# A change to a kernel

A Trainium2 kernel in Tile for eight cores. Each change is traced through the code before it is run; then its result is given, and at the end why.

## The inputs

From the reference program:

~~~python
kernel_name = 'mk_vit_tower_d1_tok_img768_r4_baa32f'
~~~

The reference program's inputs, by name, type and shape, before any split over the cores:

~~~text
x: bfloat16 [128, 3, 64, 64]
L0_tok_W: bfloat16 [192, 768]
L0_tok_b: bfloat16 [192]
L0_attn_W_attn: bfloat16 [192, 576]
L0_attn_b_attn: bfloat16 [576]
L0_attn_W_proj: bfloat16 [192, 192]
L0_attn_b_proj: bfloat16 [192]
L0_ffn_norm_scale: bfloat16 [192]
L0_ffn_gate_w: bfloat16 [16, 192]
L0_ffn_gate_b: bfloat16 [16]
L0_ffn_mlp1_w: bfloat16 [16, 768, 192]
L0_ffn_mlp1_b: bfloat16 [16, 768]
L0_ffn_mlp2_w: bfloat16 [16, 192, 384]
L0_ffn_mlp2_b: bfloat16 [16, 192]
~~~

## The kernel

This version passes the check below. Parts that the changes do not touch are left out, as marked.

~~~python
import math
from contextlib import ExitStack
import numpy as np
import ml_dtypes
from concourse import mybir
from concourse.masks import make_identity
ACT = mybir.ActivationFunctionType
ALU = mybir.AluOpType
F32 = mybir.dt.float32
BF = mybir.dt.bfloat16
AX = mybir.AxisListType
NH, HD, T, C, E = 12, 16, 16, 192, 16
EPS = 1e-5
ALPHA = 1.702
GLU_CAP = ALPHA * 7.0 / (1.0 + math.exp(-ALPHA * 7.0))
PR1 = 15.0
PRE1 = 5.0
EMB1 = 0.5
READY1 = 0.0
def input_shard_spec():
    ranks = ("core_a", "core_b", "hbm")
# ... lines 22 to 28 stand in the diff
    parts = {}
    sel = np.zeros((128, 128), np.float32)
    for p in range(128):
        sel[p, (p // 16) * 16:(p // 16) * 16 + 16] = 1.0
    parts["bd"] = sel
    qm = np.zeros((128, 96), np.float32)
    for p in range(96):
        qm[p, (p // 16) * 16:(p // 16) * 16 + 16] = 1.0
    parts["qm"] = qm
    cl = np.zeros((128, 96), np.float32)
    cr = np.zeros((128, 16), np.float32)
    for j in range(16):
        cl[j, j::16] = 1.0
        cr[j, j + 1:] = -1e30
    parts["cl"] = cl
    parts["cr"] = cr
    inv = 1.0 / 10000.0 ** (np.arange(0, HD, 2, dtype=np.float32) / HD)
    fr = np.arange(T, dtype=np.float32)[:, None] * inv[None, :]
    sin = np.repeat(np.sin(fr), 2, axis=-1)
    sin[:, 0::2] *= -1.0
    st = np.zeros((128, 2, 16), np.float32)
# ... lines 50 to 52 left out
    parts["sin"] = st.reshape(128, 32)
    offs, cols, o = {}, [], 0
    for k, v in parts.items():
        offs[k] = (o, o + v.shape[1])
        o += v.shape[1]
        cols.append(v)
    cos = _cos_table().view(np.uint16)
    offs["cos"] = (o, o + cos.shape[1])
    return offs, np.concatenate([np.concatenate(cols, axis=1).astype(ml_dtypes.bfloat16).view(np.uint16), cos], axis=1)
def _cos_table():
    inv = 1.0 / 10000.0 ** (np.arange(0, HD, 2, dtype=np.float32) / HD)
    fr = np.arange(T, dtype=np.float32)[:, None] * inv[None, :]
    cos = np.repeat(np.cos(fr), 2, axis=-1)
    ct = np.zeros((128, 2, 16), np.float32)
# ... lines 67 to 69 left out
    return ct.reshape(128, 32).astype(np.float32)
class Bank:
    def __init__(self, make, prev):
        self.make, self.prev, self.ops, self.tile = make, prev, [], None
    def get(self):
        if self.tile is None:
            self.tile = self.make()
        return self.tile
class Plan:
    LAT = 0.2
    def __init__(self):
        self.ops, self.last, self.wr, self.rd = [], {}, {}, {}
        self.xn = []
        self.fillers, self.warm, self.warm_at, self.cols = [], True, 5.0, {}
# ... lines 84 to 88 left out
    def op(self, eng, dur, fn, r=(), w=(), pr=0.0, ready=0.0, after=(), cols=None):
        i = len(self.ops)
        if cols is not None:
            self.cols[i] = cols
        deps = set(after)
        for k in r:
            deps.update(self.wr.get(k, ()))
            self.rd.setdefault(k, []).append(i)
        for k in w:
            deps.update(self.rd.get(k, ()))
            deps.update(self.wr.get(k, ()))
            self.wr.setdefault(k, []).append(i)
        for k in list(r) + list(w):
            b = k[0] if isinstance(k, tuple) else k
            if isinstance(b, Bank):
                if b.prev is not None:
                    deps.update(b.prev.ops)
                b.ops.append(i)
        deps.discard(i)
        self.ops.append((eng, dur, fn, sorted(deps), pr, ready))
        return i
    def run(self):
# ... lines 111 to 118 left out
        free, cand, order, fin, win = {}, {}, [], {}, []
        for i in range(n):
            if not left[i]:
                cand.setdefault(self.ops[i][0], []).append(i)
        for _ in range(n):
            best = None
            for e, lst in cand.items():
                if not lst:
                    continue
                f = free.get(e, 0.0)
                s0 = min(max(f, rt[i]) for i in lst)
                now = [i for i in lst if max(f, rt[i]) <= s0 + 1e-9]
                c = min(now, key=lambda i: (self.ops[i][4], i))
                st = max(f, rt[c])
                for i in lst:
                    if self.ops[i][4] < self.ops[c][4] and max(f, rt[i]) < st + 0.75 * self.ops[c][1]:
# ... lines 135 to 139 left out
            dur = self.ops[c][1]
            if e == "PE":
                if self.warm and st > self.warm_at and self.ops[c][4] < 19:
# ... lines 143 to 150 left out
                for fn, first, last, lat in self.fillers:
                    if k and c != last and (0.0 if first is None else fin.get(first, 1e9)) + lat <= f0 + 1e-6 and last not in fin:
                        order.append((f0, (fn, k)))
                        win.append((st, 128 * k))
# ... lines 155 to 157 left out
                win.append((st, self.cols.get(c, 300 * dur)))
            end = st + dur
            fin[c] = end
            free[e] = end
            order.append((st, c))
            for u in users[c]:
                same = self.ops[u][0] == e
                lat = (0.13 if e == "DVE" else 0.06 if e == "ACT" else 0.0) if same else self.LAT
                rt[u] = max(rt[u], end + lat)
                left[u] -= 1
                if not left[u]:
                    cand.setdefault(self.ops[u][0], []).append(u)
        for _, c in order:
            if isinstance(c, tuple):
                c[0](c[1])
            else:
                self.ops[c][2]()
def kernel(tc, ins, outs):
    nc = tc.nc
# ... lines 177 to 183 stand in the diff
        tc.sbuf_pool(name="act", bufs=1) as ap,
        tc.sbuf_pool(name="moe", bufs=1) as mp,
# ... lines 186 to 192 stand in the diff
        cc = stack.enter_context(tc.collective(
            replica_groups=[list(range(8))], shared_outs=[W1[:, :, :, j, :] for j in range(2)] + [W2[:], og[0][:], og[1][:]], sems=6))
        P = Plan()
        V, A_, G, T_ = nc.vector, nc.scalar, nc.gpsimd, nc.tensor
        def bank(tag, shape, dt=F32):
            return P.rot(tag, lambda: pp.tile(shape, dt, name="ps_" + tag, tag=tag))
        def ring(nm, n, bufs, shape, dt=BF):
            tag = f"{nm}{n % bufs}"
            return P.rot(tag, lambda: mp.tile(shape, dt, name=tag, tag=tag))
        act = lambda n: 0.055 + n / 1200
        dvp = lambda n: 0.065 + n / 960
        dv2 = lambda n: 0.07 + n / 1920
        dv4 = lambda n: 0.065 + n / 3840
        pool2 = lambda n: 0.05 + n / 460
        x_sb = [cp.tile([96, 2, 512], BF, name=f"x_sb{u}") for u in range(2)]
        cbt = cp.tile([128, cb.shape[1]], mybir.dt.uint16, name="cbt")
        wk = cp.tile([96, 2, 768], BF, name="wk")
        ident = cp.tile([128, 128], BF, name="ident")
        tokb = cp.tile([1, 192], BF, name="tokb")
        w1n = cp.tile([128, 2, 6, 192], BF, name="w1n")
        w2n = cp.tile([96, 2, 2, 384], BF, name="w2n")
        wat = cp.tile([97, 2, 576], BF, name="wat")
# ... lines 215 to 223 stand in the diff
        eps2 = cp.tile([128, 1], F32, name="eps2")
# ... lines 225 to 238 stand in the diff
        sinT = K["sin"].rearrange("p (a t) -> p a t", a=2)
        rows = (96, 97)
        order = [2 * r + j for j in range(2) for r in range(8)]
        row = lambda name: ins[name][:].rearrange("(a c) -> a c", a=1)
        sp, aq, gq = nc.sync, nc.scalar, nc.gpsimd
        def load(key, eng, dst, src_, ready):
            P.op({id(sp): "SP", id(aq): "ACT", id(gq): "POOL"}[id(eng)], 0.01, lambda: eng.dma_start(out=dst, in_=src_), w=[key + "@"], pr=-5)
            P.op("X" + key, 0.0, lambda: None, r=[key + "@"], w=[key], ready=ready)
        xs = ins["x"][:, :, :, :].rearrange("(u k b) c h w -> u k (b c h w)", u=2, k=2)
        load("x0", sp, x_sb[0][:], xs[0].rearrange("k (q f) -> q k f", f=512), 2.5)
        load("wk", aq, wk[:], ins["L0_tok_W"][:, :].rearrange("(k p) f -> p k f", p=96), 3.4)
        load("tokb", sp, tokb[:], row("L0_tok_b"), 3.6)
        load("x1", sp, x_sb[1][:], xs[1].rearrange("k (q f) -> q k f", f=512), 4.0)
        load("w1n0", aq, w1n[:, 0], ins["L0_ffn_mlp1_w"][0].rearrange("(p t) h -> p t h", p=128), 4.9)
        load("b1n", sp, b1n[:], ins["L0_ffn_mlp1_b"][:, :], 5.0)
        load("wat", sp, wat[0:96], ins["L0_attn_W_attn"][:, :].rearrange("(k p) f -> p k f", p=96), 5.7)
        load("wab", sp, wat[96:97, 1, :], row("L0_attn_b_attn"), 5.8)
        load("w2n", sp, w2n[:], ins["L0_ffn_mlp2_w"][:, :, :].rearrange("j (k p) i -> p j k i", p=96), 6.7)
        load("cbt", sp, cbt[:], cb_d[:, :], 7.2)
        load("gwn", gq, gwn[:], ins["L0_ffn_gate_w"][:, :], 7.5)
        load("nsr", gq, nsr[:], row("L0_ffn_norm_scale"), 7.5)
# ... lines 260 to 270 stand in the diff
        P.op("DVE", 0.07, lambda: V.memset(eps1[:], EPS), w=["eps1"], pr=-5)
# ... lines 272 to 280 stand in the diff
        zz = cp.tile([128, 128], BF, name="zz")
        P.op("DVE", 0.07, lambda: V.memset(zz[:], 0.0), w=["zz"], pr=-9)
        def filler(tag):
            spare = bank(tag, [128, 128])
            def fill(k):
                for _ in range(k):
                    T_.matmul(spare.get()[:], zz[:], zz[:], start=True, stop=True)
            return fill
        def fill3(k):
            for _ in range(k):
                T_.matmul(h[0].get()[:, 256:384], zz[:], zz[:], start=False, stop=False, skip_group_check=True)
        fill1 = filler("acc1")
        h = [bank(f"acc{u}", [128, 512]) for u in range(2)]
        def tok_weights(c, pr):
            ps = bank(("A1", "B1", "T1")[c], [128, 2, 192], BF)
            def tr():
                for s in range(2):
                    for k in range(2):
                        T_.transpose(ps.get()[:, s, k * 96:(k + 1) * 96], wv[:, k, s, :, c], ident[0:96, 0:96])
            P.op("PE", 0.32, tr, r=["wk", "ident"], w=[ps], pr=pr)
            e, f, d = ("DVE", V.tensor_copy, dvp(384)) if c == 1 else ("ACT", A_.copy, act(384))
            P.op(e, d, lambda: f(out=wkT[:, 2 * c:2 * c + 2, :], in_=ps.get()[:]), r=[ps], w=["wkT"] if False else [("wkT", c)], pr=pr)
        def embed(u, pr):
            xv = x_sb[u][:].rearrange("p k (r w q) -> p k w r q", r=8, w=4, q=16)
            for k in range(2):
                ps = bank((f"T{u}", f"A{u}")[k], [128, 4, 96], BF)
                e, f, d = ("DVE", V, 0.2)
                P.op(e, d, lambda k=k, f=f: f.tensor_copy(out=xr[u][:, k].rearrange("p w (r q) -> p w r q", q=16), in_=xv[:, k]), r=[f"x{u}"], w=[f"xr{u}{k}"], pr=pr, ready=READY1 * u)
                def tr(k=k, ps=ps):
                    for w in range(4):
                        T_.transpose(ps.get()[:, w, :], xr[u][:, k, w, :], ident[0:96, 0:96])
                P.op("PE", 0.32, tr, r=[f"xr{u}{k}", "ident"], w=[ps], pr=pr - 0.1)
                dv = pat[u][:].rearrange("p (c s) (k b h w) -> p c s k b h w", s=2, k=2, b=4, h=4)
                e, f, d = (("ACT", A_.copy, act(128)), ("DVE", V.tensor_copy, dvp(128)))[k if u == 0 else 0]
                for c in range(3):
                    P.op(e, d, lambda k=k, c=c, f=f, ps=ps: f(out=dv[:, c, :, k], in_=ps.get()[:].rearrange("p w (b c h s) -> p c s b h w", b=4, c=3, h=4)[:, c]),
                         r=[ps], w=[f"pat{u}{2 * c}", f"pat{u}{2 * c + 1}"] if False else [f"pat{u}{c}{k}"], pr=pr)
            for ch in range(6):
                if ch == 0 and u == 1:
                    P.fillers.append((fill1, None, len(P.ops), 0.0))
                P.op("PE", 0.16, lambda ch=ch: T_.matmul(h[u].get()[:, 0:192], pat[u][:, ch, :], wkT[:, ch, :], start=(ch == 0), stop=False),
                     r=[f"pat{u}{ch // 2}0", f"pat{u}{ch // 2}1", ("wkT", ch // 2)], w=[h[u]], pr=pr)
            P.op("PE", 0.16, lambda: T_.matmul(h[u].get()[:, 0:192], ones[:], tokb[:], start=False, stop=True), r=["ones", "tokb"], w=[h[u]], pr=pr)
        def rotated(pr):
            rv = wrot[:].rearrange("p k (i g) -> p k i g", g=2)
            av = wat[:, :, 0:384].rearrange("p k (i g) -> p k i g", g=2)
# ... lines 327 to 360 stand in the diff
                    for k in range(2):
                        T_.transpose(ps2.get()[:, a, k * 96:(k + 1) * 96], w2n[:, j, k, a:384:3], ident[0:96, 0:96])
            P.op("PE", 0.48, tr2, r=["w2n", "ident"], w=[ps2], pr=pr + 0.5, cols=432)
# ... lines 364 to 370 stand in the diff
            )):
                s_ = 2 * j + i
                def send(s_=s_, fn=fn):
                    incs[s_] = fn()
                P.op("POOL", 0.2, send, r=keys, w=["order", ("sent", s_)], pr=-1)
                P.op("NET", t_net, lambda: None, r=[("sent", s_)], w=[("net", s_)])
                P.op(f"NETL{s_}", 1.5, lambda: None, r=[("net", s_)], w=[("W", s_)])
        def wait_all():
            for j in range(2):
                cc.wait_inc(cc.sems[2 * j], incs[2 * j], acquire=[W1[:, :, :, j, :]])
                cc.wait_inc(cc.sems[2 * j + 1], incs[2 * j + 1], acquire=[W2[:, j]])
        def layer_stats(nm, u, pr):
            st = ap.tile([128, 6], F32, name=f"st{nm}{u}")
            mv = ap.tile([128, 2], F32, name=f"mv{nm}{u}")
            P.op("DVE", 0.265, lambda: V.bn_stats(st[:], h[u].get()[:, 0:192]), r=[h[u]], w=[f"st{nm}{u}"], pr=pr)
            P.op("DVE", 0.075, lambda: V.bn_aggr(mv[:], st[:]), r=[f"st{nm}{u}"], w=[f"mv{nm}{u}"], pr=pr)
            return mv, f"mv{nm}{u}"
        def apply_act(o, ok, u, mv, r, rk, nm, pr, i_=None):
            nb = ap.tile([128, 1], F32, name=f"nb{nm}{u}")
            P.op("DVE", 0.07, lambda: V.scalar_tensor_tensor(nb[:], mv[:, 0:1], -1.0, r[:], op0=ALU.mult, op1=ALU.mult), r=[rk], w=[f"nb{nm}{u}"], pr=pr)
            P.op("ACT", 0.4, lambda: A_.activation(o[:], h[u].get()[:, 0:192], ACT.Identity, scale=r[:], bias=nb[:]), r=[h[u], f"nb{nm}{u}"], w=[ok], pr=pr)
        def rsq(mv, mvk, scale, eps, nm, u, pr):
            r = ap.tile([128, 1], F32, name=f"r{nm}{u}")
            lv = ap.tile([128, 1], F32, name=f"lv{nm}{u}")
            if u == 1 and nm != "a":
                P.op("DVE", 0.1, lambda: V.tensor_scalar(lv[:], mv[:, 1:2], scale, eps[:], op0=ALU.mult, op1=ALU.add), r=[mvk], w=[f"lv{nm}{u}"], pr=pr)
                P.op("POOL", 0.5, lambda: G.tensor_tensor(r[:], lv[:], nhalf[:], op=ALU.pow), r=[f"lv{nm}{u}", "nhalf"], w=[f"r{nm}{u}"], pr=pr)
            else:
                P.op("ACT", 0.19, lambda: A_.activation(lv[:], mv[:, 1:2], ACT.Ln, scale=scale, bias=eps[:]), r=[mvk, "eps1", "eps2"], w=[f"lv{nm}{u}"], pr=pr)
                P.op("ACT", 0.1, lambda: A_.activation(r[:], lv[:], ACT.Exp, scale=-0.5), r=[f"lv{nm}{u}"], w=[f"r{nm}{u}"], pr=pr)
            return r, f"r{nm}{u}"
        xn2s, bcs, cts = [None, None], [None, None], [None, None]
        def bcast(u, n_, tag, pr):
            bc = bank(tag, [128, 4, 128])
            def bmm():
                for q in range(4):
                    e = order[4 * n_ + q]
                    T_.matmul(bc.get()[:, q, :], ident[0:16, e:e + 1].broadcast_to([16, 128]), cts[u][:], start=True, stop=True)
            P.op("PE", 0.3, bmm, r=[f"ct{u}"], w=[bc], pr=pr, cols=64)
            P.op("ACT", act(512), lambda: A_.activation(bcs[u][:, 4 * n_:4 * n_ + 4, :], bc.get()[:], ACT.Copy, scale=1.0 / ALPHA), r=[bc], w=[f"bc{u}{n_}"], pr=pr)
        def phase_a(u, pr, pr2=None):
            A, B, Tb = f"A{u}", f"B{u}", f"T{u}"
# ... lines 413 to 417 left out
            if u == 0:
                P.op("DVE", 0.385, lambda: V.tensor_scalar(xn[:], h[u].get()[:, 0:192], mv[:, 0:1], rstd[:], op0=ALU.subtract, op1=ALU.mult), r=[h[u], rk], w=[f"xn{u}"], pr=pr)
            else:
                apply_act(xn, f"xn{u}", u, mv, rstd, rk, "a", pr)
            P.xn.append(len(P.ops) - 1)
            ps = bank(Tb, [96, 2, 128], BF)
            def tr(ps=ps):
                for k in range(2):
                    T_.transpose(ps.get()[:, k, :], xn[:, k * 96:(k + 1) * 96], ident[:])
            P.op("PE", 0.22, tr, r=[f"xn{u}"], w=[ps], pr=pr)
            P.op("DVE", 0.2, lambda ps=ps: V.tensor_copy(xnT[u][0:96], ps.get()[:]), r=[ps], w=[f"xnT{u}"], pr=pr)
            X = xnT[u]
            pq = []
            for g in range(2):
                p_ = bank(AB[g], [96, 2, 2, 128])
                for i_, wsrc, wkk in ((0, wrot, "wrot"), (1, wat, "wat")):
                    def mm(g=g, p_=p_, i_=i_, wsrc=wsrc):
                        for a in range(2):
                            o = a * 192 + g * 96
                            for k in range(2):
                                n = rows[k]
                                T_.matmul(p_.get()[:, i_, a, :], wsrc[0:n, k, o:o + 96], X[0:n, k, :], start=(k == 0), stop=(k == 1))
# ... lines 440 to 450 left out
            for g in range(2):
# ... lines 452 to 454 left out
                P.op("DVE", dvp(256), lambda g=g, rb=rb: V.tensor_tensor(t4(rb[:]), t4(pq[g].get()[:, 0]), tab(sinT), op=ALU.mult), r=[pq[g], "cbt"], w=[f"rc{u}{g}"], pr=pr)
                P.op("DVE", dvp(256), lambda g=g, qc=qc: V.tensor_tensor(t4(qc[:]), t4(pq[g].get()[:, 1]), tab(cosT), op=ALU.mult), r=[pq[g], "cbt"], w=[f"qc{u}{g}"], pr=pr)
                P.op("DVE", dv2(256), lambda rb=rb, qc=qc: V.tensor_tensor(qc[:], qc[:], rb[:], op=ALU.add), r=[f"rc{u}{g}", f"qc{u}{g}"], w=[f"qd{u}{g}"], pr=pr)
                P.op("DVE", dv2(768), lambda qc=qc, qx=qx: V.tensor_tensor(
                    qx[:],
                    qc[:, 0].rearrange("p (b t) -> p b t", t=16).unsqueeze(2).broadcast_to([96, 8, 6, 16]),
                    K["qm"][0:96].rearrange("p (h t) -> p h t", t=16).unsqueeze(1).broadcast_to([96, 8, 6, 16]),
                    op=ALU.mult), r=[f"qd{u}{g}", "cbt"], w=[f"qx{u}{g}"], pr=pr)
                sc = bank(AB[g], [96, 8, 16])
                P.op("PE", 0.11, lambda sc=sc: T_.matmul(sc.get()[:], K["cl"][0:16, :], K["cr"][0:16].unsqueeze(1).broadcast_to([16, 8, 16]), start=True, stop=False, skip_group_check=True),
                     r=["cbt"], w=[sc], pr=pr)
                def smm(sc=sc, qc=qc, qx=qx):
                    for b in range(8):
                        T_.matmul(sc.get()[:, b, :], qx[:, b].rearrange("p h t -> p (h t)"), qc[:, 1, b * 16:(b + 1) * 16],
                                  start=False, stop=(b == 7), skip_group_check=True)
                P.op("PE", 0.65 * pe, smm, r=[f"qx{u}{g}", f"qd{u}{g}"], w=[sc], pr=pr, cols=96)
                scs.append(sc)
            P.op("ACT", act(192), lambda: A_.copy(out=vaug[u][:, :, 0:16], in_=vp.get()[:].rearrange("p (h d) -> p h d", d=16)), r=[vp], w=[f"v{u}"], pr=pr + 0.4)
            pr2 = pr if pr2 is None else pr2
            yn = ap.tile([128, 12, 16], BF, name=f"yn{u}")
            pxs = []
            for g in range(2):
# ... lines 477 to 482 left out
                P.op("DVE", 0.2, lambda sc=sc, mx=mx: V.tensor_reduce(mx[:], sc.get()[:], axis=AX.X, op=ALU.max), r=[sc], w=[f"mx{u}{g}"], pr=pr)
                P.op("DVE", 0.2, lambda sc=sc, mx=mx, sd=sd: V.tensor_tensor(sd[:], sc.get()[:], mx[:].unsqueeze(2).broadcast_to([96, 8, 16]), op=ALU.subtract), r=[sc, f"mx{u}{g}"], w=[f"sd{u}{g}"], pr=pr)
                P.op("ACT", 0.2, lambda sd=sd, pr_=pr_: A_.activation(pr_[:], sd[:].rearrange("p a b -> p (a b)"), ACT.Exp), r=[f"sd{u}{g}"], w=[f"pr{u}{g}"], pr=pr)
                pT = bank((Tb, A)[g], [128, 96], BF)
                P.op("PE", 0.11, lambda pT=pT, pr_=pr_: T_.transpose(pT.get()[:], pr_[:], ident[0:96, 0:96]), r=[f"pr{u}{g}"], w=[pT], pr=pr2)
                P.op("ACT", 0.14, lambda pT=pT, pTs=pTs: A_.copy(out=pTs[:], in_=pT.get()[:]), r=[pT], w=[f"pTs{u}{g}"], pr=pr2)
                P.op("DVE", dv2(768), lambda px=px, pTs=pTs: V.tensor_tensor(
                    px[:],
                    pTs[:].rearrange("p (h t) -> p h t", t=16).unsqueeze(2).broadcast_to([128, 6, 8, 16]),
                    K["bd"].rearrange("p (b t) -> p b t", t=16).unsqueeze(1).broadcast_to([128, 6, 8, 16]),
                    op=ALU.mult), r=[f"pTs{u}{g}", "cbt"], w=[f"px{u}{g}"], pr=pr2)
                pxs.append(px)
            for g in range(2):
                y = bank((B, Tb)[g], [128, 6, 17])
                def av(y=y, g=g):
                    for hh in range(6):
                        T_.matmul(y.get()[:, hh, :], pxs[g][:, hh].rearrange("p b t -> p (b t)"), vaug[u][:, 6 * g + hh, :], start=True, stop=True)
                P.op("PE", 0.18, av, r=[f"px{u}{g}", f"v{u}", f"vo{u}"], w=[y], pr=pr2)
                rs = ap.tile([128, 6, 1], F32, name=f"rs{u}{g}")
                P.op("DVE", 0.1, lambda y=y, rs=rs: V.reciprocal(rs[:], y.get()[:, :, 16:17]), r=[y], w=[f"rs{u}{g}"], pr=pr2)
                P.op("DVE", 0.17, lambda y=y, rs=rs, g=g: V.tensor_tensor(yn[:, 6 * g:6 * g + 6], y.get()[:, :, 0:16], rs[:].broadcast_to([128, 6, 16]), op=ALU.mult), r=[y, f"rs{u}{g}"], w=[f"yn{u}{g}"], pr=pr2)
                ps = bank((A, B)[g], [96, 128], BF)
                P.op("PE", 0.11, lambda ps=ps, g=g: T_.transpose(ps.get()[:], yn[:].rearrange("p h d -> p (h d)")[:, g * 96:(g + 1) * 96], ident[:]), r=[f"yn{u}{g}"], w=[ps], pr=pr2)
                P.op("ACT", 0.16, lambda ps=ps, g=g: A_.copy(out=yT[u][0:96, g, :], in_=ps.get()[:]), r=[ps], w=[f"yT{u}{g}"], pr=pr2)
                P.op("PE", 0.16, lambda g=g: T_.matmul(h[u].get()[:, 0:192], yT[u][0:rows[g], g, :], wpr[0:rows[g], g, :], start=False, stop=(g == 1), skip_group_check=True),
                     r=[f"yT{u}{g}", f"yTo{u}", "wpr", "wpb"], w=[h[u]], pr=pr2)
                P.last_proj = len(P.ops) - 1
            mv2, mvk2 = layer_stats("b", u, pr2)
            fac, fk = rsq(mv2, mvk2, 1.0 + EPS, eps2, "b", u, pr2)
            tn = ap.tile([128, 192], BF, name=f"tn{u}")
# ... lines 513 to 531 stand in the diff
            P.op("DVE", 0.08, lambda: V.max(m8[:], gp.get()[:]), r=[gp], w=[f"m8{u}"], pr=pg)
            if u == 0:
                nm = mk("nm", 1)
                P.op("DVE", 0.07, lambda: V.tensor_scalar(nm[:], m8[:, 0:1], -1.0, None, op0=ALU.mult), r=[f"m8{u}"], w=[f"nm{u}"], pr=pg)
                P.op("ACT", 0.16, lambda: A_.activation(eg[:], gp.get()[:], ACT.Exp, bias=nm[:]), r=[gp, f"nm{u}"], w=[f"eg{u}", "expdone"], pr=pg)
            else:
                gd, th, dn = mk("gd", 16), mk("th", 16), mk("dn", 16)
                P.op("DVE", 0.12, lambda: V.tensor_scalar(gd[:], gp.get()[:], m8[:, 0:1], None, op0=ALU.subtract), r=[gp, f"m8{u}"], w=[f"gd{u}"], pr=pg)
                P.op("ACT", 0.08, lambda: A_.activation(th[:], gd[:], ACT.Tanh, scale=0.5), r=[f"gd{u}"], w=[f"th{u}"], pr=pg)
                P.op("DVE", 0.08, lambda: V.tensor_scalar(dn[:], th[:], -1.0, 1.0, op0=ALU.mult, op1=ALU.add), r=[f"th{u}"], w=[f"dn{u}"], pr=pg)
                P.op("DVE", 0.08, lambda: V.reciprocal(dn[:], dn[:]), r=[f"dn{u}"], w=[f"dr{u}"], pr=pg)
                P.op("DVE", 0.08, lambda: V.scalar_tensor_tensor(eg[:], th[:], 1.0, dn[:], op0=ALU.add, op1=ALU.mult), r=[f"dr{u}"], w=[f"eg{u}"], pr=pg)
            P.op("DVE", 0.15, lambda: V.scalar_tensor_tensor(em[:], gp.get()[:], m8[:, 3:4], eg[:], op0=ALU.is_ge, op1=ALU.mult, accum_out=es[:]), r=[gp, f"eg{u}", f"m8{u}"], w=[f"em{u}"], pr=pg)
            P.op("DVE", 0.075, lambda: V.reciprocal(er[:], es[:]), r=[f"em{u}"], w=[f"er{u}"], pr=pg)
            P.op("DVE", 0.14, lambda: V.tensor_scalar(cb_[:], em[:], er[:], None, op0=ALU.mult), r=[f"em{u}", f"er{u}"], w=[f"cb{u}"], pr=pg)
            ps3 = bank(Tb, [16, 128], BF)
            P.op("PE", 0.1, lambda: T_.transpose(ps3.get()[:], cb_[:], ident[:]), r=[f"cb{u}"], w=[ps3], pr=pg)
            P.op("DVE", 0.13, lambda: V.tensor_copy(ct[:], ps3.get()[:]), r=[ps3], w=[f"ct{u}"], pr=pg)
            bs = ap.tile([128, 16, 128], BF, name=f"bcs{u}")
            bcs[u] = bs
            cts[u] = ct
            for n_ in range(2 if u == 0 else 4):
                bcast(u, n_, Tb, pg + 1)
            rstd2, rk2 = rsq(mv2, mvk2, 1.0, eps1, "c", u, pr2 + 23.0)
            x2 = ap.tile([128, 192], F32, name=f"xn2{u}")
# ... lines 557 to 608 stand in the diff
                cc.wait_inc(cc.sems[4 + u], inc, acquire=[og[u][:]])
                nc.sync.dma_start(
# ... lines 611 to 617 stand in the diff
        embed(1, EMB1)
        rotated(0.1)
        weight_pieces(0, 7.0)
# ... lines 621 to 627 stand in the diff
        x2_0 = P.x2
# ... lines 629 to 634 stand in the diff
~~~

## The check

Each version is built for the chip and then run in the instruction-level simulator with its race detector on. The run must end, and the outputs must be finite and agree with the reference within bounds. A version can fail by a data race, a semaphore race, a deadlock, NaN or inf, wrong values, a read of memory that it has not written, or a refusal by the build. The simulator fills memory that was never written with NaN and refuses most reads of bytes that still belong to an earlier tile. Tile gives a tile its slot at its first write; tiles of one tag take their slots in the order in which the code first writes them, while other ready work may be reordered; a deadlock over slots is found when the kernel is built.

## Change 1, to the kernel above

~~~diff
--- before.py
+++ after.py
@@ -22,7 +22,6 @@
     return {
         "x": (ranks, None, None, None),
         "L0_ffn_mlp1_w": (ranks, None, None),
-        "L0_ffn_mlp1_b": (ranks, None),
         "L0_ffn_mlp2_w": (ranks, None, None),
     }
 def _bf16_constants():
@@ -177,7 +176,6 @@
     out = outs[0]
     offs, cb = _bf16_constants()
     cb_d = nc.inline_tensor(cb, name="cb")
-    one_d = nc.inline_tensor(np.tile(np.repeat(np.array([0.0, 1.0], np.float32), 128), 6).reshape(1, 2, 768).astype(ml_dtypes.bfloat16), name="oned")
     ET = mybir.EngineType
     with (
         tc.sbuf_pool(name="const", bufs=1) as cp,
@@ -186,7 +184,7 @@
         tc.psum_pool(name="ps", bufs=1) as pp,
         ExitStack() as stack,
     ):
-        W1 = cp.tile([128, 2, 8, 2, 768], BF, name="W1")
+        W1 = cp.tile([128, 3, 8, 2, 384], BF, name="W1")
         W2 = cp.tile([128, 2, 8, 576], BF, name="W2")
         og = [cp.tile([64, 8, 384], BF, name=f"og{u}") for u in range(2)]
         stack.enter_context(tc.manual_schedule(engines={ET.PE, ET.Activation, ET.DVE, ET.Pool, ET.SP}))
@@ -215,9 +213,11 @@
         wpr = cp.tile([97, 2, 192], BF, name="wpr")
         gwn = cp.tile([16, 192], BF, name="gwn")
         nsr = cp.tile([1, 192], BF, name="nsr")
-        gT = cp.tile([97, 2, 16], BF, name="gT")
-        b1n = cp.tile([2, 768], BF, name="b1n")
-        b1p = cp.tile([2, 768], BF, name="b1p")
+        gT = cp.tile([64, 3, 16], BF, name="gT")
+        gbr = cp.tile([1, 16], BF, name="gbr")
+        b1n = cp.tile([16, 768], BF, name="b1n")
+        bg = cp.tile([128, 3, 16], F32, name="bg")
+        bl = cp.tile([128, 3, 16], F32, name="bl")
         b2 = cp.tile([16, 192], BF, name="b2")
         ones = cp.tile([1, 128], BF, name="ones")
         eps1 = cp.tile([128, 1], F32, name="eps1")
@@ -225,14 +225,14 @@
         nhalf = cp.tile([128, 1], F32, name="nhalf")
         xnT = [cp.tile([97, 2, 128], BF, name=f"xnT{u}") for u in range(2)]
         yT = [cp.tile([97, 2, 128], BF, name=f"yT{u}") for u in range(2)]
-        tT = [cp.tile([128, 2, 128], BF, name=f"tT{u}") for u in range(2)]
+        tT = [cp.tile([128, 3, 128], BF, name=f"tT{u}") for u in range(2)]
         vaug = [cp.tile([128, NH, 17], BF, name=f"vaug{u}") for u in range(2)]
         pat = [cp.tile([128, 6, 128], BF, name=f"pat{u}") for u in range(2)]
         xr = [cp.tile([96, 2, 4, 128], BF, name=f"xr{u}") for u in range(2)]
         wkT = cp.tile([128, 6, 192], BF, name="wkT")
         wrot = cp.tile([97, 2, 384], BF, name="wrot")
-        nsc = cp.tile([96, 2], F32, name="nsc")
-        m1 = cp.tile([128, 2, 2, 768], BF, name="m1")
+        nsc = cp.tile([128, 3], F32, name="nsc")
+        m1 = cp.tile([128, 2, 3, 384], BF, name="m1")
         m2 = cp.tile([128, 2, 576], BF, name="m2")
         K = {k: cbt[:, a:b].bitcast(F32 if k == "cos" else BF) for k, (a, b) in offs.items()}
         cosT = K["cos"].rearrange("p (a t) -> p a t", a=2)
@@ -260,11 +260,8 @@
         load("w1n1", sp, w1n[:, 1], ins["L0_ffn_mlp1_w"][1].rearrange("(p t) h -> p t h", p=128), 8.0)
         load("wpr", sp, wpr[0:96], ins["L0_attn_W_proj"][:, :].rearrange("(k p) f -> p k f", p=96), 10.2)
         load("wpb", sp, wpr[96:97, 1, :], row("L0_attn_b_proj"), 10.5)
-        load("gTb", sp, gT[96:97, 1, :], row("L0_ffn_gate_b"), 11.0)
+        load("gTb", sp, gbr[:], row("L0_ffn_gate_b"), 11.0)
         load("b2", sp, b2[:], ins["L0_ffn_mlp2_b"][:, :], 11.5)
-        P.op("POOL", 1.7, lambda: G.memset(m1[96:128].rearrange("p j k f -> p (j k f)").bitcast(F32), 0.0), w=["m1z"], pr=-8)
-        P.op("SP", 0.5, lambda: sp.dma_start(out=m1[96:97, :, 0, :], in_=one_d[:, :, :]), r=["m1z"], w=["Wone@"], pr=-3)
-        P.op("Xone", 2.2, lambda: None, r=["Wone@"], w=["Wone"])
         P.op("ACT", 1.3, lambda: nc.scalar.preload_act_table_set("natural_log_exp_and_others"), pr=-4)
         P.op("POOL", 1.0, lambda: make_identity(nc, ident[:]), w=["ident"], pr=-6)
         P.op("DVE", 0.07, lambda: V.memset(ones[:], 1.0), w=["ones"], pr=-5)
@@ -272,9 +269,7 @@
         P.op("DVE", 0.07, lambda: V.memset(eps2[:], EPS * EPS), w=["eps2"], pr=-5)
         P.op("DVE", 0.07, lambda: V.memset(nhalf[:], -0.5), w=["nhalf"], pr=-5)
         for u in range(2):
-            for lst, nm in ((xnT, "xnT"), (yT, "yT"), (tT, "tT")):
-                if nm == "tT":
-                    P.op("DVE", 0.27, lambda t_=lst[u]: V.memset(t_[96:128, :, :], 0.0), w=[f"{nm}o{u}"], pr=-4 + u)
+            for lst, nm in ((xnT, "xnT"), (yT, "yT")):
                 P.op("DVE", 0.27, lambda t_=lst[u]: V.memset(t_[96:97, :, :], 1.0), w=[f"{nm}o{u}"], pr=-4 + u)
             P.op("POOL", 0.06, lambda u=u: G.memset(vaug[u][:, :, 16:17], 1.0), w=[f"vo{u}"], pr=-5)
         wv = wk[:].rearrange("p k (s f c) -> p k s f c", s=2, c=3)
@@ -327,34 +322,35 @@
             for g in range(2):
                 P.op("POOL", 0.52, lambda g=g: G.tensor_copy(rv[0:96, :, :, g], av[0:96, :, :, 1 - g]), r=["wat"], w=["wrot"], pr=pr)
                 P.op("POOL", 0.31, lambda g=g: G.tensor_copy(rv[96:97, 1, :, g], av[96:97, 1, :, 1 - g]), r=["wab"], w=["wrot"], pr=pr)
-        def bias_rows(pr):
-            P.op("POOL", 1.13, lambda: G.tensor_copy(b1p[:].rearrange("e (t p) -> e t p", t=6), b1n[:].rearrange("e (p t) -> e t p", t=6)), r=["b1n"], w=["b1p"], pr=pr)
-            for j in range(2):
-                P.op("SP", 0.5, lambda j=j: sp.dma_start(out=m1[96:97, j, 1, :], in_=b1p[j:j + 1, :]), r=["b1p", "m1z"], w=[f"Wb@{j}"], pr=-2)
-                P.op(f"Xb{j}", 2.2, lambda: None, r=[f"Wb@{j}"], w=[f"Wb{j}"])
         def small_prep(pr):
-            ps = bank("B1", [96, 2, 16], BF)
+            ps = bank("B1", [64, 3, 16], BF)
             def tr():
-                for k in range(2):
-                    T_.transpose(ps.get()[:, k, :], gwn[:, k * 96:(k + 1) * 96], ident[0:16, 0:16])
+                for k in range(3):
+                    T_.transpose(ps.get()[:, k, :], gwn[:, k * 64:(k + 1) * 64], ident[0:16, 0:16])
             P.op("PE", 0.2, tr, r=["gwn", "ident"], w=[ps], pr=pr)
-            P.op("ACT", 0.08, lambda: A_.copy(out=gT[0:96, :, :], in_=ps.get()[:]), r=[ps], w=["gT"], pr=pr)
-            ps2 = bank("B1", [96, 2])
+            P.op("ACT", 0.08, lambda: A_.copy(out=gT[:], in_=ps.get()[:]), r=[ps], w=["gT"], pr=pr)
+            ps2 = bank("B1", [128, 3])
             def mm():
-                for k in range(2):
-                    T_.matmul(ps2.get()[:, k:k + 1], nsr[:, k * 96:(k + 1) * 96], ones[:, 0:1], start=True, stop=True)
+                for k in range(3):
+                    T_.matmul(ps2.get()[:, k:k + 1], nsr[:, k * 64:(k + 1) * 64].unsqueeze(1).broadcast_to([1, 2, 64]), ones[:, 0:1], start=True, stop=True)
             P.op("PE", 0.2, mm, r=["nsr", "ones"], w=[ps2], pr=pr)
             P.op("ACT", 0.06, lambda: A_.copy(out=nsc[:], in_=ps2.get()[:]), r=[ps2], w=["nsc"], pr=pr)
+            ps3 = bank("B1", [128, 3, 2, 16], BF)
+            def trb():
+                for t in range(6):
+                    T_.transpose(ps3.get()[:, t // 2, t % 2, :], b1n[:, t:768:6], ident[0:16, 0:16])
+            P.op("PE", 0.4, trb, r=["b1n", "ident"], w=[ps3], pr=pr + 1)
+            P.op("ACT", 0.12, lambda: A_.activation(bg[:], ps3.get()[:, :, 0, :], ACT.Copy, scale=ALPHA), r=[ps3], w=["bg"], pr=pr + 1)
+            P.op("ACT", 0.12, lambda: A_.activation(bl[:], ps3.get()[:, :, 1, :], ACT.Copy, bias=1.0), r=[ps3], w=["bl"], pr=pr + 1)
         incs = {}
         def weight_pieces(j, pr):
             for a in range(3):
-                ps = bank((("A1", "B1", "T1"), ("B1", "T1", "A1"))[j][a], [96, 4, 128], BF)
+                ps = bank((("A1", "B1", "T1"), ("B1", "T1", "A1"))[j][a], [128, 3, 128], BF)
                 def tr(a=a, ps=ps):
-                    for k in range(2):
-                        for g in range(2):
-                            T_.transpose(ps.get()[:, 2 * k + g, :], w1n[:, j, 2 * a + g, k * 96:(k + 1) * 96], ident[:])
-                P.op("PE", 0.43, tr, r=[f"w1n{j}", "ident"], w=[ps], pr=pr, cols=512)
-                P.op("ACT", act(512), lambda a=a, ps=ps: A_.copy(out=m1[0:96, j, :, 256 * a:256 * a + 256], in_=ps.get()[:].rearrange("p (k g) c -> p k (g c)", k=2)), r=[ps], w=[f"m1{3 * j + a}"], pr=pr)
+                    for k in range(3):
+                        T_.transpose(ps.get()[:, k, :], w1n[:, j, 2 * a:2 * a + 2, k * 64:(k + 1) * 64], ident[:])
+                P.op("PE", 0.33, tr, r=[f"w1n{j}", "ident"], w=[ps], pr=pr, cols=384)
+                P.op("ACT", act(384), lambda a=a, ps=ps: A_.copy(out=m1[:, j, :, 128 * a:128 * a + 128], in_=ps.get()[:]), r=[ps], w=[f"m1{3 * j + a}"], pr=pr)
             ps2 = bank(("A1", "B1")[j], [128, 3, 192], BF)
             def tr2():
                 for a in range(3):
@@ -364,7 +360,7 @@
             P.op("ACT", act(576), lambda: A_.copy(out=m2[:, j], in_=ps2.get()[:].rearrange("p a c -> p (a c)")), r=[ps2], w=[f"m2{3 * j}", f"m2{3 * j + 1}", f"m2{3 * j + 2}"], pr=pr + 0.5)
         def send_weights(j):
             for i, (keys, t_net, fn) in enumerate((
-                ([f"m1{3 * j + a}" for a in range(3)] + [f"Wb{j}", "Wone"], 8.8,
+                ([f"m1{3 * j + a}" for a in range(3)], 6.6,
                  lambda: cc.remote_dma_broadcast_einops(W1[:, :, :, j, :], m1[:, j], remote_sem=cc.sems[2 * j], repeat="R p k f -> S p k R f")),
                 ([f"m2{3 * j + a}" for a in range(3)], 3.3,
                  lambda: cc.remote_dma_broadcast_einops(W2[:, j], m2[:, j], remote_sem=cc.sems[2 * j + 1], repeat="R p f -> S p R f")),
@@ -513,19 +509,19 @@
             P.op("DVE", 0.385, lambda: V.tensor_scalar(tn[:], h[u].get()[:, 0:192], mv2[:, 0:1], fac[:], op0=ALU.subtract, op1=ALU.mult), r=[h[u], fk], w=[f"tn{u}"], pr=pr2)
             if u == 0:
                 P.x2 = len(P.ops) - 1
-            ps = bank(Tb, [96, 2, 128], BF)
+            ps = bank(Tb, [128, 3, 128], BF)
             def tr2(ps=ps):
-                for k in range(2):
-                    T_.transpose(ps.get()[:, k, :], tn[:, k * 96:(k + 1) * 96], ident[:])
-            P.op("PE", 0.22, tr2, r=[f"tn{u}"], w=[ps], pr=pr2)
-            P.op("DVE", 0.335, lambda ps=ps: V.tensor_tensor(tT[u][0:96], ps.get()[:], nsc[:].unsqueeze(2).broadcast_to([96, 2, 128]), op=ALU.mult), r=[ps, "nsc"], w=[f"tT{u}"], pr=pr2)
+                for k in range(3):
+                    T_.transpose(ps.get()[:, k, :], tn[:, k * 64:(k + 1) * 64].unsqueeze(1).broadcast_to([128, 2, 64]), ident[:])
+            P.op("PE", 0.3, tr2, r=[f"tn{u}"], w=[ps], pr=pr2)
+            P.op("DVE", 0.465, lambda ps=ps: V.tensor_tensor(tT[u][:], ps.get()[:], nsc[:].unsqueeze(2).broadcast_to([128, 3, 128]), op=ALU.mult), r=[ps, "nsc"], w=[f"tT{u}"], pr=pr2)
             pg = 16.0 if u == 0 else pr2
             gp = bank(Tb, [128, 16])
             def gmm():
-                for k in range(2):
-                    n = rows[k]
-                    T_.matmul(gp.get()[:], tT[u][0:n, k, :], gT[0:n, k, :], start=(k == 0), stop=(k == 1))
-            P.op("PE", 0.1, gmm, r=[f"tT{u}", f"tTo{u}", "gT", "gTb"], w=[gp], pr=pg)
+                T_.matmul(gp.get()[:], ones[:], gbr[:], start=True, stop=False)
+                for k in range(3):
+                    T_.matmul(gp.get()[:], tT[u][0:64, k, :], gT[:, k, :], start=False, stop=(k == 2))
+            P.op("PE", 0.15, gmm, r=[f"tT{u}", "gT", "gTb", "ones"], w=[gp], pr=pg)
             mk = lambda nm, f, dt=F32: ap.tile([128, f], dt, name=f"{nm}{u}")
             m8, eg, em, es, er, cb_ = mk("m8", 8), mk("eg", 16), mk("em", 16), mk("es", 1), mk("er", 1), mk("comb", 16, BF)
             ct = ap.tile([16, 128], BF, name=f"combT{u}")
@@ -557,52 +553,87 @@
             apply_act(x2, f"x2{u}", u, mv2, rstd2, rk2, "c", pr2 + 23.0)
             xn2s[u] = x2
             P.op("PE", 0.1, lambda: T_.matmul(h[u].get()[:, 0:192], ct[:], b2[:], start=False, stop=False, skip_group_check=True), r=[f"ct{u}", "b2"], w=[h[u]], pr=pr2 + 0.6)
-        spin = [0]
-        def moe(u, pr0):
-            tags = ("A0", "B0", "T0") if u == 0 else ("A1", "B1", "T1", "A0", "B0", "T0")
-            if u == 1:
-                spin[0] = 0
-            for n_ in range(12):
-                pr = pr0 + 0.1 * n_
-                pc, hf = divmod(n_, 2)
-                j, a = divmod(pc, 3)
-                if u == 0 and n_ in (3, 4):
-                    bcast(0, n_ - 1, tags[spin[0] % len(tags)], pr)
-                    spin[0] += 1
-                bk = []
-                for g in range(2):
-                    b_ = bank(tags[spin[0] % len(tags)], [128, 4, 128])
-                    spin[0] += 1
-                    def mm(b_=b_, g=g, j=j, a=a, hf=hf):
-                        for q in range(4):
-                            for k in range(2):
-                                T_.matmul(b_.get()[:, q, :], W1[:, k, 4 * hf + q, j, 256 * a + 128 * g:256 * a + 128 * g + 128], tT[u][:, k, :], start=(k == 0), stop=(k == 1))
-                    if u == 0 and n_ == 5 and g == 0:
-                        P.fillers.insert(0, (fill3, x2_0, len(P.ops), 0.2))
-                    if u == 0 and n_ == 0 and g == 1:
-                        P.fillers.append((fill2, after0, len(P.ops), 0.0))
-                    P.op("PE", 0.54, mm, r=[("W", 2 * j), f"tT{u}", f"tTo{u}", "waited"], w=[b_], pr=pr, cols=1024)
-                    bk.append(b_)
-                i = 12 * u + n_
-                s_, l_, l2, s2, a_ = (ring(nm, i, 4, [128, 4, 128]) for nm in ("s", "l", "l2", "s2", "a"))
-                P.op("ACT", act(512), lambda gl=bk[0], s_=s_: A_.activation(s_.get()[:], gl.get()[:], ACT.Silu, scale=ALPHA), r=[bk[0], "expdone", "pr10", "pr11"], w=[s_], pr=pr)
-                clip = lambda o, i_: V.tensor_scalar(o.get()[:], i_.get()[:], -6.0, 8.0, op0=ALU.max, op1=ALU.min)
-                if n_ % 2 == 0 and u == 1:
-                    P.op("DVE", dvp(512), lambda ln=bk[1], l_=l_: clip(l_, ln), r=[bk[1]], w=[l_], pr=pr)
-                else:
-                    l0 = ring("l0", i, 2, [128, 4, 128])
-                    P.op("ACT", act(512), lambda ln=bk[1], l0=l0: A_.copy(out=l0.get()[:], in_=ln.get()[:]), r=[bk[1]], w=[l0], pr=pr)
-                    P.op("DVE", dv4(512), lambda l0=l0, l_=l_: clip(l_, l0), r=[l0], w=[l_], pr=pr)
-                c0 = 8 * j + 4 * hf
-                P.op("POOL", 1.16, lambda l_=l_, l2=l2, c0=c0: G.tensor_tensor(l2.get()[:], l_.get()[:], bcs[u][:, c0:c0 + 4, :], op=ALU.mult), r=[l_, f"bc{u}{2 * j + hf}"], w=[l2], pr=pr)
-                P.op("DVE", dv4(512), lambda s_=s_, s2=s2: V.tensor_scalar(s2.get()[:], s_.get()[:], GLU_CAP, None, op0=ALU.min), r=[s_], w=[s2], pr=pr)
-                P.op("DVE", dv2(512), lambda s2=s2, l2=l2, a_=a_: V.tensor_tensor(a_.get()[:], s2.get()[:], l2.get()[:], op=ALU.mult), r=[s2, l2], w=[a_], pr=pr)
-                def mm2(a_=a_, n_=n_, j=j, a=a, hf=hf):
+        used = {t: -1 for t in ("A0", "B0", "T0", "A1", "B1", "T1")}
+        stamp = [0]
+        def next_tag(i):
+            pool_ = ("A0", "B0", "T0") + (("A1", "B1") if i >= 4 else ()) + (("T1",) if i >= 7 else ())
+            t = min(pool_, key=lambda t_: used[t_])
+            used[t] = stamp[0]
+            stamp[0] += 1
+            return t
+        GL, LN = {}, {}
+        pri = lambda i: (20.0, 40.0)[i // 12] + 0.1 * (i % 12)
+        def split(i):
+            u, n_ = divmod(i, 12)
+            pc, hf = divmod(n_, 2)
+            j, a = divmod(pc, 3)
+            return u, n_, j, a, hf
+        def slot(s):
+            parts, keys, w = [], ["waited"], []
+            for g, t_, dct in ((0, s, GL), (1, s - 1, LN)):
+                if not 0 <= t_ < 48:
+                    continue
+                i, hh = divmod(t_, 2)
+                if hh == 0:
+                    dct[i] = bank(next_tag(i), [128, 4, 128])
+                u, _, j, a, hf = split(i)
+                parts.append((g, dct[i], u, j, a, hf, 2 * hh))
+                keys += [("W", 2 * j), f"tT{u}"]
+                w.append(dct[i])
+            def mm():
+                for q in range(2):
+                    for k in range(3):
+                        for g, b_, u, j, a, hf, q0 in parts:
+                            lo, hi = 64 * g, 64 * g + 64
+                            T_.matmul(b_.get()[:, q0 + q, :], W1[lo:hi, k, 4 * hf + q0 + q, j, 128 * a:128 * a + 128], tT[u][lo:hi, k, :],
+                                      start=(k == 0), stop=(k == 2))
+            return P.op("PE", 0.4, mm, r=keys, w=w, pr=pri(min(s, 47) // 2) + 0.05 * (s % 2), cols=768)
+        def glu(i):
+            u, n_, j, a, hf = split(i)
+            s_, s2 = (ring(nm, i, 4, [128, 4, 128]) for nm in ("s", "s2"))
+            def silu():
+                for q in range(4):
+                    e = 2 * (4 * hf + q) + j
+                    A_.activation(s_.get()[:, q, :], GL[i].get()[:, q, :], ACT.Silu, scale=ALPHA, bias=bg[:, a, e:e + 1])
+            P.op("ACT", 0.65, silu, r=[GL[i], "expdone", "pr10", "pr11", "bg"], w=[s_], pr=pri(i))
+            P.op("DVE", dv4(512), lambda: V.tensor_scalar(s2.get()[:], s_.get()[:], GLU_CAP, None, op0=ALU.min), r=[s_], w=[s2], pr=pri(i))
+            return s2
+        def lin(i, s2):
+            u, n_, j, a, hf = split(i)
+            pr = pri(i)
+            l0, l_, l2, a_ = (ring(nm, i, 4, [128, 4, 128]) for nm in ("l0", "l", "l2", "a"))
+            e0 = 8 * hf + j
+            if i % 2 == 0 or i in (1, 3):
+                def cp_():
                     for q in range(4):
-                        T_.matmul(h[u].get()[:, 0:192], a_.get()[:, q, :], W2[:, j, 4 * hf + q, 192 * a:192 * a + 192], start=False, stop=(n_ == 11 and q == 3), skip_group_check=True)
-                P.op("PE", 0.4, mm2, r=[a_, ("W", 2 * j + 1), "waited"], w=[h[u]], pr=pr, cols=768)
+                        A_.activation(l0.get()[:, q, :], LN[i].get()[:, q, :], ACT.Identity, bias=bl[:, a, e0 + 2 * q:e0 + 2 * q + 1])
+                P.op("ACT", 0.65, cp_, r=[LN[i], "bl"], w=[l0], pr=pr)
+            else:
+                P.op("DVE", dvp(512), lambda: V.tensor_tensor(l0.get()[:], LN[i].get()[:], bl[:, a, e0:e0 + 7:2].unsqueeze(2).broadcast_to([128, 4, 128]), op=ALU.add),
+                     r=[LN[i], "bl"], w=[l0], pr=pr)
+            P.op("DVE", dv4(512), lambda: V.tensor_scalar(l_.get()[:], l0.get()[:], -6.0, 8.0, op0=ALU.max, op1=ALU.min), r=[l0], w=[l_], pr=pr)
+            c0 = 8 * j + 4 * hf
+            mul = lambda eng: lambda: eng.tensor_tensor(l2.get()[:], l_.get()[:], bcs[u][:, c0:c0 + 4, :], op=ALU.mult)
+            if i % 4 == 2:
+                P.op("DVE", dv2(512), mul(V), r=[l_, f"bc{u}{2 * j + hf}"], w=[l2], pr=pr)
+            else:
+                P.op("POOL", 1.16, mul(G), r=[l_, f"bc{u}{2 * j + hf}"], w=[l2], pr=pr)
+            P.op("DVE", dv2(512), lambda: V.tensor_tensor(a_.get()[:], s2.get()[:], l2.get()[:], op=ALU.mult), r=[s2, l2], w=[a_], pr=pr)
+            full = i >= 22
+            def mm2():
+                for q in range(4):
+                    rhs = W2[:, j, 4 * hf + q, 192 * a:192 * a + 192]
+                    if full:
+                        T_.matmul(h[u].get()[:, 0:192], a_.get()[:, q, :], rhs, start=False, stop=(q == 3 and i == 23), skip_group_check=True)
+                    else:
+                        T_.matmul(h[u].get()[:, 0:192], a_.get()[0:64, q, :], rhs[0:64], start=False, stop=False, skip_group_check=True)
+                        T_.matmul(h[1 - u].get()[:, 192:384], a_.get()[64:128, q, :], rhs[64:128], start=False, stop=False, skip_group_check=True)
+            P.op("PE", 0.4, mm2, r=[a_, ("W", 2 * j + 1), "waited"], w=[h[u]] + ([] if full else [("hB", u)]), pr=pr, cols=768)
+        def finish(u, pr):
+            xb = ap.tile([128, 192], F32, name=f"xb{u}")
+            P.op("DVE", 0.27, lambda: V.tensor_tensor(xb[:], h[1 - u].get()[:, 192:384], xn2s[u][:], op=ALU.add), r=[("hB", u), f"x2{u}"], w=[f"xb{u}"], pr=pr)
             ob = ap.tile([128, 192], BF, name=f"ob{u}")
-            P.op("DVE", 0.27, lambda: V.tensor_tensor(ob[:], h[u].get()[:, 0:192], xn2s[u][:], op=ALU.add), r=[h[u], f"x2{u}"], w=[f"ob{u}"], pr=pr0 - 10)
+            P.op("DVE", 0.27, lambda: V.tensor_tensor(ob[:], h[u].get()[:, 0:192], xb[:], op=ALU.add), r=[h[u], f"xb{u}"], w=[f"ob{u}"], pr=pr)
             def send():
                 ogv = og[u][:].rearrange("q r (w f) -> q r w f", w=2)
                 inc = cc.remote_dma_broadcast_einops(ogv, ob[:], remote_sem=cc.sems[4 + u], repeat="R (q w) f -> S q R w f", sizes={"w": 2})
@@ -611,7 +642,23 @@
                     out=out[:, :, :].rearrange("(r u b) (n w) c -> u (b n) r (w c)", r=8, u=2, w=2)[u],
                     in_=og[u][:],
                 )
-            P.op("POOL", 0.2, send, r=[f"ob{u}"], w=["order"], pr=pr0 - 10)
+            P.op("POOL", 0.2, send, r=[f"ob{u}"], w=["order"], pr=pr)
+        def moe():
+            pend = {}
+            for s in range(49):
+                if s == 0:
+                    P.fillers.append((fill2, after0, len(P.ops), 0.0))
+                    P.fillers.insert(0, (fill3, x2_0, len(P.ops), 0.2))
+                slot(s)
+                if s % 2 == 1:
+                    pend[s // 2] = glu(s // 2)
+                elif s:
+                    i = s // 2 - 1
+                    lin(i, pend.pop(i))
+                    if i in (3, 4):
+                        bcast(0, i - 1, next_tag(i), pri(i))
+                    if i in (11, 23):
+                        finish(i // 12, pri(i) - 10)
         for c in range(3):
             tok_weights(c, 0.0)
         embed(0, 0.0)
@@ -621,7 +668,6 @@
         send_weights(0)
         weight_pieces(1, 8.0)
         send_weights(1)
-        bias_rows(0.5)
         small_prep(9.0)
         phase_a(0, 1.0)
         fill2, after0 = filler("B0"), P.last_proj
@@ -629,6 +675,5 @@
         P.fillers.append((fill3, P.xn[0], after0, 0.2))
         P.op("POOL", 0.01, wait_all, r=["order"], w=["waited"], pr=10)
         phase_a(1, PRE1, PR1)
-        moe(0, 20.0)
-        moe(1, 40.0)
+        moe()
         P.run()
~~~

### Trace

1. The hunks in order:
 - `L0_ffn_mlp1_b` leaves the shard spec, so each core sees all its rows. `one_d` goes.
 - `W1` becomes `[128, 3, 8, 2, 384]`, `m1` `[128, 2, 3, 384]`, `tT` `[128, 3, 128]`, `gT` `[64, 3, 16]`. `gbr`, `bg` and `bl` are new, and `b1n` is `[16, 768]`.
 - The m1 memset, its one-row DMA, the tT memsets and `bias_rows` go.
 - `small_prep` gains a third B1 bank. `weight_pieces` transposes in 64-wide pieces. `send_weights` drops the keys `Wb`, `Wone`.
 - Phase A's second transpose and `gmm` use three pieces of 64.
 - `moe` becomes `slot`, `glu`, `lin`, `finish` over 24 items, with tags from `next_tag` and partial sums in `h[1-u][:, 192:384]`.

2. Are all bytes of the resized buffers written? Each `m1` transpose takes `w1n[:, j, 2*a:2*a+2, k*64:(k+1)*64]`, 2x64 columns, giving 128 partitions by 128; three k and three a fill 3x384. Rows 0-63 hold the gate, 64-127 the linear half. `tT[u][:]` is written whole from a `[128, 3, 128]` PSUM tile holding each 64 features twice, and `nsc` repeats the scale likewise. No pad row remains, so the removed memsets protect nothing still read.

3. Do the biases survive the removal? `b1n[:, t:768:6]` is `[16, 128]`, transposed to `[128, 16]`, matching rows `(p t)` of `w1n`. Even t goes to `bg` times ALPHA, odd t to `bl` plus 1, which replaces the old one-row. `glu` uses e = 2*(4*hf+q)+j: for hf=1, q=3, j=1 this is 15. `lin`'s slice `e0:e0+7:2` with e0=9 gives 9, 11, 13, 15. The keys "bg" and "bl" are read by the users. The expert order agrees with `order`. The gate bias now comes from `gbr` with "gTb" and "ones" among the reads.

4. Are the operands legal? The lhsT and rhs pair starts at partition 0 or 64 on both sides, a valid row position. Several stationary operands are three-dimensional, such as `[128, 2, 64]` with step 0; the code already uses a step-0 stationary operand, `ident[0:16, e:e+1].broadcast_to([16, 128])`, though a two-dimensional one. The Trainium skill's SBUF page allows later dims as element steps along the partition. Whether the builder compares shapes is not printed, so a small doubt stays.

5. Does a new bank miss a reader of its predecessor? `P.op` takes `b.prev.ops` at registration, so readers must be registered earlier.
 - s=0: GL0=A0. s=1: LN0=B0, then glu(0). s=2: GL1=T0, lin(0).
 - s=3: LN1=A0; silu(0) is already registered. s=4: GL2=B0; lin(0) is registered. s=5: LN2=T0; glu(1) is registered.
 - s=6: GL3=A0 after lin(1). s=7: LN3=B0 after glu(2). s=8: GL4=A1; the bcast takes T0 after lin(2).
 - s=10: GL5=A0, the bcast takes B0 after lin(3). s=14: GL7=T1.
 - s=48: only LN23's second half, then lin(23).
Every predecessor's reader precedes. The rings of 4 hold similarly: lin(i) is registered before glu(i+4).

6. Can `fill2` touch its B0 spare after LN0 takes B0? Its last op is slot 0. Slot 1 writes GL0 after slot 0, so LN0's first write follows the end of the filler window. `fill3` likewise ends at slot 0.

7. Do row tiles collide in a bank? The Trainium skill's PSUM page says different row tiles may not write one bank at once. In `slot`, rows 0-63 write GL and rows 64-127 write LN, distinct banks by step 5. In `mm2`, rows 0-63 write `h[u]` and rows 64-127 write `h[1-u]`, again distinct. Between i=11 and i=12 the roles swap: row tile 64 into `h[1]`, then row tile 0 into `h[1]`. The priorities 21.1 and 40.0 leave slots of item 12 onward ready between, and the TensorE page states that matmuls complete in program order, so separation is expected there. Items 22 and 23 use all 128 rows.

8. Can the u=1 `b2` matmul, K=16 at row 0 into `h[1][:, 0:192]`, directly follow an `mm2` of u=0 that ends at rows 64-127 into `h[1]`? It waits for x2(1) at priority 38, so it may land inside u=0's MoE. Its key `h[1]` does not order it against `("hB", 0)`. Adjacency depends on modelled times in lines left out; it is possible but not shown.

9. Do the unstarted columns accumulate properly? `embed(1)` with `start=True` clears the bits of the whole acc1 bank, so the first mm2 overwrites columns 192-383. In acc0, `fill3` has left zeros in 256-383 and clear bits in 192-255; both give the right sum. No later `start=True` targets either bank. `full` items 22 and 23 put both halves in `h[1]`; `finish` adds `h[1-u][:, 192:384]`, x2 and `h[u]`.

10. Do DVE or ACT reads of `h[1]` collide with hB writes lacking that key? `h[1]` is one tile, and same-bank accesses by two engines in a tile are serialized in emission order. The Plan emits one topological order, which also gives no cycle. `finish(0)`'s reads are guarded the same way.

11. Does the send match? Source `[128, 3, 384]` to `[128, 3, 8, 384]` fits `R p k f -> S p k R f`; m1's keys cover all writers, and the waits still acquire the same slices. W1 shrinks by 12288 bytes per partition, more than the added rings.

12. Weighing: values, banks and initialisation close. The riskiest new access is rows 64-127 writing `h[1-u][:, 192:384]`, closed by the bank split in `mm2` and the whole-bank clear in `embed`. The leftover doubts are `b2` adjacency and the stationary shapes, neither shown to fail. A pass is forecast.

Verdict before the run: it passes the check (chance of passing: 66 in 100).

### Result

The version was refused by the build.

~~~text
AssertionError: matmul: the stationary operand (lhsT) lowers to [[2304, 128], [192, 2], [1, 64]], which must be a [K, M] pattern with exactly one free dimension (got 3 dims including the partition dim); slice or rearrange lhsT so its free dims merge (the compiler back end: "RHS AP can only have one free dimension")
~~~

## Trying a fix

The message rejects a stationary operand with pattern [[2304, 128], [192, 2], [1, 64]]. A partition of `w1n` holds 2*6*192 = 2304 elements, so this is `w1n[:, j, 2 * a:2 * a + 2, k * 64:(k + 1) * 64]` in `weight_pieces`: two runs of 64, 192 apart, that cannot merge. The change rewrote that transpose, whose data is the stationary operand. Step 4 left exactly this shape as a doubt. The same slip stands twice more: the `tn` and `nsr` slices broadcast with step 0 to `[128, 2, 64]` and `[1, 2, 64]`. A repair must give every stationary operand one free dimension and still fill 128 output partitions. Two 64-column operands, written to partitions 0-63 and 64-127, do that without a staging tile or another copy.

~~~diff
--- before.py
+++ after.py
@@ -333,5 +333,6 @@
             def mm():
                 for k in range(3):
-                    T_.matmul(ps2.get()[:, k:k + 1], nsr[:, k * 64:(k + 1) * 64].unsqueeze(1).broadcast_to([1, 2, 64]), ones[:, 0:1], start=True, stop=True)
+                    for g in range(2):
+                        T_.matmul(ps2.get()[64 * g:64 * g + 64, k:k + 1], nsr[:, k * 64:(k + 1) * 64], ones[:, 0:1], start=True, stop=True)
             P.op("PE", 0.2, mm, r=["nsr", "ones"], w=[ps2], pr=pr)
             P.op("ACT", 0.06, lambda: A_.copy(out=nsc[:], in_=ps2.get()[:]), r=[ps2], w=["nsc"], pr=pr)
@@ -349,5 +350,6 @@
                 def tr(a=a, ps=ps):
                     for k in range(3):
-                        T_.transpose(ps.get()[:, k, :], w1n[:, j, 2 * a:2 * a + 2, k * 64:(k + 1) * 64], ident[:])
+                        for g in range(2):
+                            T_.transpose(ps.get()[64 * g:64 * g + 64, k, :], w1n[:, j, 2 * a + g, k * 64:(k + 1) * 64], ident[:])
                 P.op("PE", 0.33, tr, r=[f"w1n{j}", "ident"], w=[ps], pr=pr, cols=384)
                 P.op("ACT", act(384), lambda a=a, ps=ps: A_.copy(out=m1[:, j, :, 128 * a:128 * a + 128], in_=ps.get()[:]), r=[ps], w=[f"m1{3 * j + a}"], pr=pr)
@@ -513,5 +515,6 @@
             def tr2(ps=ps):
                 for k in range(3):
-                    T_.transpose(ps.get()[:, k, :], tn[:, k * 64:(k + 1) * 64].unsqueeze(1).broadcast_to([128, 2, 64]), ident[:])
+                    for g in range(2):
+                        T_.transpose(ps.get()[64 * g:64 * g + 64, k, :], tn[:, k * 64:(k + 1) * 64], ident[:])
             P.op("PE", 0.3, tr2, r=[f"tn{u}"], w=[ps], pr=pr2)
             P.op("DVE", 0.465, lambda ps=ps: V.tensor_tensor(tT[u][:], ps.get()[:], nsc[:].unsqueeze(2).broadcast_to([128, 3, 128]), op=ALU.mult), r=[ps, "nsc"], w=[f"tT{u}"], pr=pr2)
~~~

Each stationary operand becomes one run of 64, and the two outputs fill the same 128 partitions with the same values. Partition 64 is a legal column tile, and the halves lie in different quadrants, so a `start=True` in one leaves the other alone. No tile or buffer grows. The remaining risk is a fault that the build error hid, above all the row-tile adjacency of `b2` and `mm2` in step 8. A pass is somewhat more likely than not. Chance of passing: 66 in 100.

The patched version passed the check.

The run confirms that the build accepts the split operands and that the values agree; the patched version was not run on a chip. For the check the patch cures the fault. It gives up the single issue per piece: `weight_pieces` now issues six 128-column transposes per bank, so its `cols=384` should be 768. The `tn` and `nsr` hunks were not tested alone. "Step 4 left exactly this shape" is inexact: its example had step 0, not 192.

## Why change 1 failed

Without a DoubleRow `perf_mode`, a matmul's stationary operand must lower to a `[K, M]` pattern with exactly one free dimension. The rule comes from the builder's assertion, which quotes the compiler back end. It reaches transposes because `T_.transpose` passes its data as `lhsT`. Before the change these lines were protected: `w1n[:, j, 2 * a + g, k * 96:(k + 1) * 96]` took one `g` at a time, a single contiguous run.

On a chip. The build refuses this version, so no program exists and nothing reaches a chip.

The trace in hindsight. Step 4 went wrong. It saw that "Several stationary operands are three-dimensional, such as `[128, 2, 64]` with step 0", then set them against `ident[0:16, e:e+1].broadcast_to([16, 128])`, which has one free dim, and left "a small doubt". The skill's remark about later dims as element steps concerns addressing, not what a matmul accepts as `lhsT`. Step 2 read the `w1n` slice only for its size. The printed stationary operands of the passing kernel all have one free dim; `qx[:, b].rearrange("p h t -> p (h t)")` and the `px` operand are written flattened.

Step 7 also argued loosely: completion in program order does not keep matmuls of different row tiles from overlapping, as the TensorE page describes. The `h[1]` role swap and step 8's `b2` placement are unchanged in the patched version, which passed the simulator; on a chip they are not run.

To carry over. When a change reslices or broadcasts a matmul's or transpose's stationary operand, write out its steps and counts and check that the free dims merge into one.
